# A change to a kernel

A Trainium2 kernel in raw Bass. Each change is traced through the code before it is run; then its result is given, and at the end why.

## The inputs

From the reference program:

~~~python
kernel_name = 'mk_macaron_d1_jaxref_r4_9a4957'
~~~

The reference program's inputs, by name, type and shape:

~~~text
L0_attn_x: float32 [4, 1024, 256]
L0_attn_ln_w: float32 [256]
L0_attn_ln_b: float32 [256]
L0_attn_W_in: float32 [256, 1120]
L0_attn_conv_w: float32 [4, 1, 544]
L0_attn_conv_b: float32 [544]
L0_attn_A_log: float32 [64]
L0_attn_Dp: float32 [64]
L0_attn_dt_bias: float32 [64]
L0_attn_rms_w: float32 [512]
L0_attn_W_out: float32 [512, 256]
L0_ffn_router_w: float32 [8, 256]
L0_ffn_w1: float32 [8, 256, 512]
L0_ffn_w2: float32 [8, 512, 256]
~~~

## The kernel

This version passes the check below. Parts that the changes do not touch are left out, as marked.

~~~python
import math
from contextlib import ExitStack
import concourse.bass as bass
from concourse import mybir
F32, F16, U8 = mybir.dt.float32, mybir.dt.float16, mybir.dt.uint8
U32, I32 = mybir.dt.uint32, mybir.dt.int32
ALU = mybir.AluOpType
ACT = mybir.ActivationFunctionType
AX = mybir.AxisListType
ds = bass.ds
P = 128
B, T, D = 4, 1024, 256
E, HID = 8, 512
QT = P // B
NT = B * T // P
KD, KH = D // P, HID // P
HT = NT // 2
UNIT = 64
CAP = UNIT * P
NS = 48
WSCALE = 64.0
WN = E * KD * HID
# ... lines 23 to 25 left out
DI, DS_, DC, NH = 512, 16, 4, 64
HP = DI // NH
NB = DI // P
C_ID, C_HALF, C_QM, C_IOTA, C_ECAP, C_TAB, C_OCT, C_TOK, C_PAD, C_UNIT = range(10)
GT_, NG = 4, 8
HG = NG // 2
PACK = 8
PHASES = (((4, 24), (6, 8), (8, 39)), ((3, 16), (5, 16), (6, 8), (8, 31)))
OLD = (4, 5)
TILES = (2 * NT * P + E * (P - 1)) // P
LT = -(-TILES // PACK) * PACK
# ... lines 37 to 49 left out
def settled(r):
    i = [groups for groups, _ in PHASES[r]].index(OLD[r]) + 1
    left = 2 * OLD[r] * GT_ + E - 1 - first_tile(r, i)
    for _, n in PHASES[r][i:-1]:
# ... lines 54 to 66 stand in the diff
A_LOG_MAX = 88.0
LOG1P = ((0.4144192636013031, -0.962152361869812, 0.0742628201842308),
         (0.45970457792282104, -0.6549577116966248, 0.5710303783416748),
# ... lines 70 to 73 left out
V_LNW, V_LNB, V_CW, V_CB, V_RMS, V_DTB, V_DP, V_AL = range(8)
# ... lines 75 to 78 left out
def slot_of(r, s):
    return r * LT + s
# ... lines 81 to 86 left out
def takes(r, s):
    return sum(1 for m in TILE_AT if m % NTAKE == 0 and m <= slot_of(r, s))
# ... lines 89 to 92 left out
    def link(self, ins):
        self.n += 1
        ins.then_inc(self.sem, 1)
        self.eng.wait_ge(self.sem, self.n)
def build(nc, a, out):
    with ExitStack() as ctx:
        def sb(name, shape, dt=F32):
            return ctx.enter_context(nc.sbuf_tensor(name, shape, dt))
        def sem(name):
            return ctx.enter_context(nc.semaphore(name))
        banks = [ctx.enter_context(nc.psum_tensor(f"bank{i}", [P, 512], F32)) for i in range(6)]
# ... lines 104 to 106 left out
        weights = sb("weights", [P, 4 * 2 * WN], U8)
        halves = [weights[:, i * 2 * WN:(i + 1) * 2 * WN].bitcast(F16) for i in range(4)]
        w1, w2 = dict(zip("hl", halves[0:2])), dict(zip("hl", halves[2:4]))
        X = sb("X", [P, NT * D])
# ... lines 111 to 113 left out
        def const(i, n=None):
            return cst[:, C_OFF[i]:C_OFF[i] + (n or C_W[i])]
        ident = const(C_ID)
        ident16, before16, ones16, upto16, past16, chunk16 = (cst16[:, i * P:(i + 1) * P] for i in range(6))
        mv = sb("mv", [P, 2 * NT])
        var = sb("var", [P, NT])
        rstd = sb("rstd", [P, NT])
        mhalf = sb("mhalf", [P, NT])
        disp = nc.dram_tensor("disp", (E * CAP + SPARE * P, ROW), F16, kind="Internal").ap()
        turned_y = nc.dram_tensor("turned_y", (2 * P, DI), F32, kind="Internal").ap()
        ychosen = nc.dram_tensor("ychosen", (2 * NT * P + 2 * P * LT, D), F32, kind="Internal").ap()
        arena = sb("arena", [P, ARENA])
        lake = sb("lake", [P, LAKE])
        used = [0]
        def carve(cols, dt=F32, rows=P, of=arena):
            n = cols * (1 if dt != F16 else 0) or cols // 2
            at, used[0] = used[0], used[0] + n
            assert used[0] <= (ARENA if of is arena else LAKE), used[0]
            v = of[0:rows, at:at + n]
            return v if dt == F32 else v.bitcast(dt)
# ... lines 134 to 137 left out
        drow32 = [carve(GT_ * ROW // 2, of=lake) for p in range(2)]
        xT = [carve(2 * 2 * D, F16, of=lake) for p in range(2)]
        drow32 += [carve(GT_ * ROW // 2, of=lake) for p in range(2)]
        drow = [t.bitcast(F16) for t in drow32]
# ... lines 142 to 145 left out
        ixf = sb("ixf", [P, 2 * GT_])
# ... lines 147 to 149 left out
        ed = [sb(f"ed{p}", [P, GT_]) for p in range(2)]
        den = sb("den", [P, GT_])
        rk = sb("rk", [P, GT_ * E])
        prod = sb("prod", [P, 2 * GT_ * E])
        counted = [sb(f"counted{p}", [P, E]) for p in range(2)]
# ... lines 155 to 162 stand in the diff
        nti = sb("nti", [P, 2 * E], I32)
        ntf = sb("ntf", [P, 2 * E])
        avail = sb("avail", [P, 2 * E])
# ... lines 166 to 173 left out
        tabe = sb("tabe", [P, LT])
        tabi = sb("tabi", [1, LT // 2], I32)
        octf = sb("octf", [1, NS + NS // PACK])
# ... lines 177 to 184 stand in the diff
        hl = [carve(HID, F16) for p in range(HB)]
        ysb = [carve(D) for p in range(YB)]
        experts_end = used[0]
# ... lines 188 to 195 stand in the diff
        bd = carve(NH * B * HP)
        GT = carve(DI)
        xo = [carve(D), sb("xo", [P, D])]
        used[0] = experts_end
        diagD = carve(DI)
        upto = carve(QT * P, F16)
# ... lines 202 to 245 left out
        def S(name):
            if name not in s:
                s[name] = sem(name)
            return s[name]
        def hold(eng, name):
            eng.sem_inc(S(f"held_{name}"), 1)
        def until(routing, label):
            for at in routing:
                if at == label:
                    return
        def Xk(k):
            return X[:, ds(k * D, D)] if not isinstance(k, int) else X[:, k * D:(k + 1) * D]
        def tail(t):
            return t[:, 2 * D:ROW].bitcast(F32)
        def row(t, k, n):
            return t[:, ds(k * n, n)]
        xv = a["x"].rearrange("b (k t) d -> k b t d", t=QT)
        ov = out.rearrange("b (k t) d -> k b t d", t=QT)
        NCHUNK = E
# ... lines 265 to 287 left out
        def weight_part(k):
            n, j = k // 2, k % 2
            w, at = (w1, w2)[n // NCHUNK], (n % NCHUNK) * 1024 + j * 512
            return n, w["h"][:, at:at + 512], w["l"][:, at:at + 512], stage[n % NSTAGE][:, j * 512:(j + 1) * 512]
        def split_high(act, k):
            n, hi, lo, raw = weight_part(k)
            act.wait_ge(S(f"stage_in{n % NSTAGE}"), 16 * (n // NSTAGE + 1))
            act.activation(hi, raw, ACT.Copy, scale=WSCALE).then_inc(S("high_done"), 1)
# ... lines 296 to 302 left out
        def route_dve(dve, r, chain):
            g0 = r * NG
            if r == 0:
# ... lines 306 to 308 left out
                dve.scalar_tensor_tensor(out=by_half[:, :, 1], in0=rw[:, :].rearrange("p (c e) -> p c e", e=E), scalar=WSCALE,
                                         in1=by_half[:, :, 0], op0=ALU.mult, op1=ALU.subtract).then_inc(S("rw_low"), 1)
            def start_count():
                dve.tensor_copy(counted[0][:, :], const(C_ECAP)).then_inc(S("counted"), 1)
            def stats(g):
# ... lines 314 to 324 left out
                dve.tensor_scalar(row(var, g, GT_), v, EPS, None, ALU.add).then_inc(S("var"), 1)
            def norm(g):
                dve.wait_ge(S("rstd"), g0 + g + 1)
# ... lines 328 to 334 left out
            def low(g):
                d = drow[g % HG].rearrange("p (j c) -> p j c", c=ROW)
                for h in range(2):
                    q = 2 * g0 + pair(g, h)
                    dve.wait_ge(S("hi"), q + 1)
                    dve.tensor_tensor(d[:, 2 * h:2 * h + 2, D:2 * D], xh[q % 4].rearrange("p (j c) -> p j c", c=D),
                                      d[:, 2 * h:2 * h + 2, 0:D], ALU.subtract).then_inc(S("lo"), 1)
            oh4 = oh[:, :].rearrange("p (j two e) -> p j two e", two=2, e=E)
            rk4 = rk[:, :].rearrange("p (j e) -> p j e", e=E)
            pr4 = prod[:, :].rearrange("p (j two e) -> p j two e", two=2, e=E)
            def choose(g):
                dve.wait_ge(S("logit_ps"), 2 * g0 + pair(g, 1) + 1)
# ... lines 347 to 352 left out
                dve.tensor_tensor(dm[g % 2][:, :], top[:, :, 1], top[:, :, 0], ALU.subtract).then_inc(S("dm"), 1)
# ... lines 354 to 357 left out
                chain.link(dve.tensor_tensor(oh[:, :].rearrange("p (c e) -> p c e", e=E),
                                          const(C_IOTA).unsqueeze(1).to_broadcast([P, 2 * GT_, E]),
                                          ixf[:, :].unsqueeze(2).to_broadcast([P, 2 * GT_, E]), ALU.is_equal))
                chain.link(dve.tensor_tensor(ohb[g % 2][:, :].rearrange("p (j e) -> p j e", e=E), oh4[:, :, 0], oh4[:, :, 1],
                                          ALU.add))
# ... lines 363 to 368 stand in the diff
                                          counted[p][:, :].unsqueeze(1).to_broadcast([P, GT_, E]), ALU.add))
# ... lines 370 to 390 stand in the diff
                two = groups > OLD[r]
                cols, j = -(-n // PACK) * PACK, 2 * E if two else E
                dve.wait_ge(S("counted"), r * (NG + 1) + groups + 1)
                chain.link(dve.tensor_tensor(cnt[:, 0:E], counted[groups % 2][:, :], const(C_ECAP), ALU.subtract))
                if last:
                    dve.tensor_copy(padi[:, :], counted[0][0:1, :]).then_inc(S("pad"), 1)
# ... lines 397 to 458 left out
            if r:
                dve.wait_ge(S("m_intra"), NT)
            norm(0)
            low(0)
            for g in range(NG):
# ... lines 464 to 476 left out
                if r == 0 and g == HG:
                    for k in range(2 * NCHUNK, 2 * NCHUNK + 6):
                        split_low(dve, k)
                if g + 1 < NG:
                    low(g + 1)
# ... lines 482 to 489 stand in the diff
                        split_low(dve, k)
                if r == 0 and g == HG:
# ... lines 492 to 494 left out
                    for late in range(HG + 2, NG):
                        stats(late)
                    yield ("stats", NG - 1)
# ... lines 498 to 504 stand in the diff
            if r == 0:
                act.wait_ge(S("const_in"), 48)
                by_half = rwf[:, :].rearrange("p (c two e) -> p c two e", two=2, e=E)
                act.activation(by_half[:, :, 0], rw[:, :].rearrange("p (c e) -> p c e", e=E), ACT.Copy, scale=WSCALE)\
                    .then_inc(S("rw_high"), 1)
            def turned_rows(g):
                for h in range(2):
# ... lines 512 to 515 left out
                    act.activation(xT[h][:, :], banks[h][:, :].bitcast(F16), ACT.Copy).then_inc(S("xt"), 1)
            def rows(g):
                d = drow[g % HG].rearrange("p (j c) -> p j c", c=ROW)
                if g0 + g >= HG:
                    act.wait_ge(S(f"scat_{g % HG}"), 16 * 2 * GT_ * ((g0 + g) // HG))
# ... lines 521 to 528 left out
            def ratio(g):
                act.wait_ge(S("dm"), g0 + g + 1)
                act.activation(ed[g % 2][:, :], dm[g % 2][:, :], ACT.Exp, scale=1.0 / WSCALE).then_inc(S("ed"), 1)
# ... lines 532 to 552 left out
        def route_pe(pe, r):
            g0 = r * NG
# ... lines 555 to 557 left out
            def turned_rows(g):
                for h in range(2):
# ... lines 560 to 563 left out
                    to = banks[h][:, :].bitcast(F16)
                    for x in range(2):
                        for c in range(2 * KD):
                            at = (2 * h + x) * ROW + c * P
# ... lines 568 to 570 left out
            def logits(g):
                for h in range(2):
                    q = 2 * g0 + pair(g, h)
                    pe.wait_ge(S("xt"), q + 1)
                    if g0 + g:
                        pe.wait_ge(S("ohb"), g0 + g)
# ... lines 577 to 583 left out
            def ranks(g):
                pe.wait_ge(S("ohb"), g0 + g + 1)
                if g0 + g:
                    pe.wait_ge(S("slot"), g0 + g)
                o, to = ohb[g % 2], rank_ps
# ... lines 589 to 597 left out
            for g in range(NG):
                ranks(g)
                yield ("ranks", g)
                if g == 0 and r:
                    pe.wait_ge(S("m_GT"), NT)
                    pe.wait_ge(S("m_x"), NT)
# ... lines 604 to 608 left out
        def route_pool(pool, r):
            g0 = r * NG
# ... lines 611 to 613 left out
            def power_of(g):
                pool.wait_ge(S("var"), g0 + g + 1)
                hold(pool, "pool")
                pool.tensor_tensor(row(rstd, g, GT_), row(var, g, GT_), row(mhalf, g, GT_), ALU.pow).then_inc(S("rstd"), 1)
            def spare():
                hold(pool, "pool")
                for i in range(SPARE):
                    pool.dma_start(disp[E * CAP + i * P:E * CAP + (i + 1) * P, :], zrow[:, :]).then_inc(S("spare"), 16)
            power_of(0)
            power_of(1)
            yield ("power", 1)
            if r == 0:
                pool.memset(zrow[:, :], 0.0).then_inc(S("zrow_set"), 1)
                pool.wait_ge(S("zrow_set"), 1)
                pool.wait_ge(S("const_in"), 48)
                hold(pool, "pool")
                pool.tensor_copy(tail(zrow)[:, 0:2], const(C_TOK)[:, 2 * NT:]).then_inc(S("zrow_set"), 1)
                pool.wait_ge(S("zrow_set"), 2)
                spare()
            for g in range(NG):
                if g + 2 < (NG if r else HG + 2):
                    power_of(g + 2)
                    yield ("power", g + 2)
                pool.wait_ge(S("slot"), g0 + g + 1)
                pool.wait_ge(S("lo"), 2 * g0 + pair(g, 1) + 1)
                pool.wait_ge(S("tok"), g0 + g + 1)
                hold(pool, "pool")
                for i in range(2 * GT_):
                    j = i // 2
                    pool.indirect_dma_start(disp, bass.IndirectOffsetOnAxis(ap=sloti[g % HG][:, i:i + 1], axis=0),
                                            drow[g % HG][:, j * ROW:(j + 1) * ROW], None).then_inc(S(f"scat_{g % HG}"), 16)
                    yield ("sent", g, i)
                if r == 0 and g == HG:
                    for late in range(HG + 2, NG):
                        power_of(late)
                    yield ("power", NG - 1)
        def pads(eng, r, experts):
            eng.wait_ge(S("zrow_set"), 2)
            eng.wait_ge(S("pad"), r + 1)
            for e in experts:
                at = eng.value_load(padi[0:1, e:e + 1], min_val=0, max_val=(E - 1) * CAP + NT * P)
                eng.dma_start(disp[ds(at, P), :], zrow[:, :]).then_inc(S("padded"), 16)
        def sent(eng, r, groups):
            for j in range(HG):
                uses = len(range(j, r * NG + groups, HG))
                if uses:
                    eng.wait_ge(S(f"scat_{j}"), 16 * 2 * GT_ * uses)
        def padded(eng, r):
            eng.wait_ge(S("padded"), 16 * E * (r + 1))
            eng.wait_ge(S("spare"), 16 * SPARE)
        COMBINE_AT, LOAD_AT, STORE_AT = 53, 57, 58
        EARLY = TILES - COMBINE_AT
# ... lines 666 to 673 left out
        def pool_tail(r, s):
            return s >= last_first(r) + XIN
        def rows_in(r, s):
            m = slot_of(r, s)
            return sum(16 if pool_tail(*TILE_AT[j]) else 32 for j in TILE_AT if j <= m and j % XIN == m % XIN)
        def tails_in(r, s):
# ... lines 680 to 686 stand in the diff
                i = phase_of(r, s)
                if s == first_tile(r, i):
# ... lines 689 to 691 left out
                at = first_row(sp, words, r, s)
# ... lines 693 to 698 left out
                was = before(XIN, r, s)
                if was:
                    sp.wait_ge(S("up"), number(*was) + 1)
                    sp.wait_ge(S("didx"), takes(*was))
                x = slot_of(r, s) % XIN
                sp.dma_start(xTh[x].rearrange("p (c t) -> p c t", t=P), disp[ds(at, P), 0:2 * D], transpose=True)\
                    .then_inc(S(f"xin_{x}"), 16)
                if not pool_tail(r, s):
                    sp.dma_start(xtail[x], disp[ds(at, P), 2 * D:ROW]).then_inc(S(f"xin_{x}"), 16)
                if s in SP_TURNS and r == 0:
                    until(turns, SP_TURNS[s])
                if r and s >= LOAD_AT:
                    if s == LOAD_AT:
                        all_stored(sp, number(r, settled(r)))
                    n = TILES - LOAD_AT
                    for k in range((s - LOAD_AT) * EARLY // n, (s - LOAD_AT + 1) * EARLY // n):
# ... lines 715 to 721 left out
        def experts_store(pool, r, routing, turns=()):
            until(routing, ("sent", 3, 2 * GT_ - 1) if r else ("power", NG - 1))
            words = {}
            for s in range(TILES):
                n = number(r, s)
                if s + XIN < TILES and pool_tail(r, s + XIN):
                    if s == last_first(r):
                        pool.wait_ge(S("table"), phase_no(r, len(PHASES[r]) - 1) + 1)
                        padded(pool, r)
                        sent(pool, r, NG)
                    at = first_row(pool, words, r, s + XIN)
                    pool.wait_ge(S("didx"), takes(*before(XIN, r, s + XIN)))
                    hold(pool, "pool")
                    x = slot_of(r, s + XIN) % XIN
                    pool.dma_start(xtail[x], disp[ds(at, P), 2 * D:ROW])\
                        .then_inc(S(f"tail_in{slot_of(r, s + XIN) // NTAKE % 2}"), 16)
                pool.wait_ge(S("didx"), takes(r, s))
                pool.wait_ge(S("ysb"), n + 1)
                hold(pool, "pool")
                place = slot_of(r, s) % NIDX
                pool.indirect_dma_start(ychosen, bass.IndirectOffsetOnAxis(ap=didx[:, place:place + 1], axis=0),
                                        ysb[n % YB][:, :], None).then_inc(S(f"yst_{n % YB}"), 16)
# ... lines 744 to 752 left out
        def experts_pe(pe, r, routing, turns=()):
            until(routing, ("logits", 4) if r else ("turned", 5))
            words = {}
# ... lines 756 to 774 left out
            def up(s):
                n, at = number(r, s), slot_of(r, s) % XIN
                pe.wait_ge(S(f"xin_{at}"), rows_in(r, s))
# ... lines 778 to 790 left out
            def down(s):
                n = number(r, s)
                pe.wait_ge(S("hl"), n + 1)
                if n >= 2:
                    pe.wait_ge(S("ysb"), n - 1)
# ... lines 796 to 815 left out
        def down_ps(n):
            return banks[4 + n % 2][:, 0:D]
        ACT_AT = ({1: ("rows", 6), 2: ("ratio", 5), 4: ("turned", 6), 8: ("rows", 7), 9: ("ratio", 6), 11: ("turned", 7),
                   14: ("ratio", 7)},
# ... lines 820 to 826 stand in the diff
            def relu(s):
                n = number(r, s)
# ... lines 829 to 833 left out
                act.activation(hr[n % 2][:, :], up_ps(n)[:, :], ACT.Relu, scale=1.0 / WSCALE).then_inc(S("hr"), 1)
# ... lines 835 to 838 left out
            def yout(s):
                n = number(r, s)
# ... lines 841 to 847 stand in the diff
                if s >= 2:
                    yout(s - 2)
                if s in ACT_AT[r]:
                    until(routing, ACT_AT[r][s])
                if s in ACT_TURNS and r == 0:
# ... lines 853 to 866 left out
        def experts_dve(dve, r, routing, chain, turns=()):
            def take(s0):
                w = min(NTAKE, TILES - s0)
                if pool_tail(r, s0):
                    dve.wait_ge(S(f"tail_in{slot_of(r, s0) // NTAKE % 2}"), tails_in(r, s0))
                for s in range(s0, s0 + w):
                    if not pool_tail(r, s):
                        dve.wait_ge(S(f"xin_{slot_of(r, s) % XIN}"), rows_in(r, s))
                    was = before(NIDX, r, s)
                    if was:
# ... lines 877 to 888 stand in the diff
                if n >= 2:
                    dve.wait_ge(S("hl"), n - 1)
                dve.tensor_tensor(hq[n % 2][:, :], hr[n % 2][:, :], hr[n % 2][:, :], ALU.mult).then_inc(S("hq"), 1)
# ... lines 892 to 895 left out
                dve.tensor_tensor(hl[n % HB][:, :], hq[n % 2][:, :], hh[n % HB][:, :], ALU.subtract).then_inc(S("hl"), 1)
            until(routing, ("place", 3) if r else ("split",))
            for s in range(TILES):
                low(number(r, s))
                if s % NTAKE == 1:
                    take(s - 1)
                if s in DVE_AT[r]:
                    until(routing, DVE_AT[r][s])
                if s in DVE_TURNS and r == 0:
# ... lines 905 to 934 stand in the diff
            for b in range(B):
                act.dma_start(out[b].rearrange("(k t) d -> t k d", t=QT)[:, g * n:(g + 1) * n, :],
                              X[b * QT:(b + 1) * QT, g * n * D:(g + 1) * n * D].rearrange("t (k d) -> t k d", d=D))\
# ... lines 938 to 956 left out
        def after(eng, name, count):
            if count > 0:
                eng.wait_ge(S(name), count)
        def inside(k):
            return 0 <= k < NT
# ... lines 962 to 969 left out
        def mamba_dve(dve, routing, chain):
# ... lines 971 to 976 left out
            for n in range(3):
# ... lines 978 to 981 left out
                dve.tensor_tensor(rest_of_bias[:, :], rest_of_bias[:, :], part, ALU.subtract).then_inc(S("m_one"), 1)
# ... lines 983 to 991 left out
            dve.tensor_scalar(negA[:, :], negA[:, :], -1.0, None, ALU.mult).then_inc(S("m_negA"), 1)
            dve.wait_ge(S("m_negA"), 1)
            def stats(k):
                dve.wait_ge(S("m_xsum"), 32 * (k + 1))
# ... lines 996 to 999 left out
                dve.tensor_scalar(ma[:, 9:10], ma[:, 7:8], 1.0 + EPS, EPS * EPS, ALU.mult, ALU.add).then_inc(S("m_va"), 1)
            def norm(k):
                dve.wait_ge(S("m_ra"), k + 1)
                after(dve, "m_xm", k)
                dve.tensor_scalar(xn[:, :], Xk(k), ma[:, 6:7], ma[:, 11:12], ALU.subtract, ALU.mult).then_inc(S("m_xn"), 1)
                dve.tensor_scalar(ma[:, 12:13], ma[:, 10:11], 1.0, None, ALU.add).then_inc(S("m_shift"), 1)
# ... lines 1006 to 1130 left out
        def mamba_pool(pool, routing):
# ... lines 1132 to 1146 left out
            def add_out(k):
                pool.wait_ge(S("m_x"), k + 1)
                pool.wait_ge(S("m_xm"), k + 1)
                pool.dma_start(Xk(k), xo[k % 2][:, :], accum_op=ALU.add).then_inc(S("m_xout"), 16)
            def add_carried(k):
                pool.wait_ge(S("m_yd"), k + 1)
                pool.wait_ge(S("m_yi"), k + 1)
                pool.dma_start(yi[k % 2][:, :], yc[:, :], accum_op=ALU.add).then_inc(S("m_car"), 16)
            def add_state(k):
                pool.wait_ge(S("m_hn"), k + 1)
                pool.wait_ge(S("m_Hd"), k + 1)
                pool.dma_start(Hs[:, :], hn[:, :], accum_op=ALU.add).then_inc(S("m_state"), 16)
            def add_turned(k):
                p = k % 2
                pool.wait_ge(S("m_yw"), 64 * (k + 1))
# ... lines 1162 to 1170 stand in the diff
                if inside(i + 3):
                    add_choice(i + 3, 0)
                    yield ("choice", i + 3, 0)
# ... lines 1174 to 1190 left out
                if i == NT:
                    until(routing, ("sent", 0, 2 * GT_ - 1))
# ... lines 1193 to 1201 stand in the diff
                sp.wait_ge(S("m_dtx"), k + 1)
                after(sp, "m_intra", k)
# ... lines 1204 to 1206 left out
            def move(k):
# ... lines 1208 to 1211 left out
                for j in range(4):
                    sp.dma_start(whole.rearrange("(b t) (j c) -> j t b c", b=B, j=4)[j],
                                 y1[j * QT:(j + 1) * QT, :].rearrange("t (b c) -> t b c", b=B)).then_inc(S("m_yw"), 16)
            yield from mamba_load(sp)
# ... lines 1216 to 1230 stand in the diff
            act.wait_ge(S("m_in"), 16 * 6)
            act.wait_ge(S("m_alog"), 2)
            act.activation(negA[:, :], negA[:, :], ACT.Exp).then_inc(S("m_expA"), 1)
            act.wait_ge(S("table"), len(PHASES[0]))
# ... lines 1235 to 1246 stand in the diff
                act.activation(ee[:, :], sums_ps, ACT.Exp, scale=1.0 / ASCALE).then_inc(S("m_ee"), 1)
            def decays(k, g):
# ... lines 1249 to 1256 left out
            def turned_gate(k):
                act.wait_ge(S("m_GTp"), k + 1)
                after(act, "m_o", k)
                act.activation(GT[:, :], banks[1][:, :], ACT.Copy).then_inc(S("m_GT"), 1)
            def gate_in(k):
# ... lines 1262 to 1264 left out
                act.activation(tz[:, :], banks[3][:, :], ACT.Tanh, scale=0.5).then_inc(S("m_tz"), 1)
            def shifted(k):
                act.wait_ge(S("m_shift"), 2 * (k + 1))
                act.activation(Xk(k), Xk(k), ACT.Identity, scale=ma[:, 12:13], bias=ma[:, 13:14]).then_inc(S("m_xm"), 1)
            def normed(k):
                act.wait_ge(S("m_xT"), k + 1)
                after(act, "m_z", k - 1)
                for c in range(KD):
                    m = act.activation(xnT[k % 2][:, c * P:(c + 1) * P], banks[0][:, c * P:(c + 1) * P], ACT.Identity,
                                       scale=vc(V_LNW, c, 1), bias=vc(V_LNB, c, 1))
                m.then_inc(S("m_xnT"), 1)
            def out_of_heads(k):
                after(act, "m_yw", 64 * k)
                act.wait_ge(S("m_intra"), k + 1)
                act.activation(y1[:, :].rearrange("t (b r e) -> t r b e", b=B, e=HP),
                               banks[6][:, :].rearrange("t (r b e) -> t r b e", b=B, e=HP), ACT.Copy).then_inc(S("m_y1"), 1)
            def tanh_conv(k):
# ... lines 1282 to 1285 left out
                act.activation(th[:, :], cv[k % 2][:, :], ACT.Tanh, scale=0.5).then_inc(S("m_th"), 1)
            def steps(k):
# ... lines 1288 to 1290 left out
                act.activation(v_[:, :], v_ps, ACT.Copy).then_inc(S("m_v"), 1)
                act.wait_ge(S("m_abs"), 2 * k + 1)
                act.activation(e_[:, :], vabs[:, :], ACT.Exp, scale=-1.0).then_inc(S("m_abs"), 1)
            def factors(k):
# ... lines 1295 to 1304 left out
            def channels_bc(k):
# ... lines 1306 to 1310 left out
                act.activation(taps(p, DC - 1, QT)[:, NB], banks[2][:, 0:P].rearrange("p (b t) -> p b t", t=QT),
                               ACT.Copy).then_inc(S("m_Ub"), 1)
            def channels(k):
# ... lines 1314 to 1317 left out
                for j in range(NB):
                    act.activation(cv[p][:, j * P:(j + 1) * P], banks[1][:, j * P:(j + 1) * P], ACT.Identity,
                                   scale=vc(V_CW, j * DC + DC - 1, 1), bias=vc(V_CB, j, 1))
                act.activation(taps(p, DC - 1, QT)[:, 0:NB], banks[1][:, :].rearrange("p (j b t) -> p j b t", b=B, t=QT),
                               ACT.Copy).then_inc(S("m_U"), 1)
            def high_log(k):
                act.wait_ge(S("m_log"), k + 1)
                after(act, "m_Lp", 4 * (k - 1))
                act.activation(a16[k % 2][:, 0:NH], a_[:, :], ACT.Copy).then_inc(S("m_high"), 1)
            def spread_c(k):
                act.wait_ge(S("m_g"), k + 1)
                after(act, "m_inter", k - 1)
                act.activation(cm[k % 2][:, :], bc[k % 2][B * DS_:, :], ACT.Copy).then_inc(S("m_cm"), 1)
            def finish(k):
# ... lines 1332 to 1334 left out
                act.activation(xo[k % 2][:, :], banks[5][:, 0:D], ACT.Identity, scale=mss[:, 2:3]).then_inc(S("m_x"), 1)
            def skipped(k):
                act.wait_ge(S("m_xdp"), k + 1)
                after(act, "m_G", k - 1)
                act.activation(yi[k % 2][:, :], banks[3][:, :], ACT.Copy).then_inc(S("m_yd"), 1)
            def state(k):
                act.wait_ge(S("m_sp"), k + 1)
                after(act, "m_state", 16 * k)
                act.activation(hn[:, :], banks[7][:, 0:DI // 2], ACT.Copy).then_inc(S("m_hn"), 1)
            def turned_b(k):
                act.wait_ge(S("m_cbp"), k + 1)
                act.wait_ge(S("m_cb"), k + 1)
                act.activation(bt[k % 2][:, :], bt_ps, ACT.Copy).then_inc(S("m_bt"), 1)
            for i in range(FIRST, LAST):
                if inside(i):
# ... lines 1350 to 1358 stand in the diff
                    decays(i, 3)
                if inside(i - 1):
# ... lines 1361 to 1610 left out
def constants():
# ... lines 1612 to 1614 left out
    same = p // QT == q // QT
    parts = {
        C_ID: p == q,
        C_HALF: np.where(p < B * DS_, 0.25, 0.5) * (p % (B * DS_) // DS_ == q // QT),
        C_QM: p % QT <= np.arange(QT)[None, :],
        C_IOTA: np.broadcast_to(np.arange(E)[None, :], (P, E)),
# ... lines 1621 to 1627 stand in the diff
    }
    c32 = np.concatenate([np.asarray(parts[i], np.float32) for i in range(len(C_W))], axis=1)
    c16 = np.concatenate([p == q, p < q, np.ones((P, P), bool), same & (p <= q), same & (p > q),
                          p // QT == q % (B * DS_) // DS_], axis=1).astype(np.float16)
    s_, t = np.arange(P)[None, None, :], np.arange(QT)[None, :, None]
    r_ = np.arange(P)[:, None, None]
    upto = (r_ // QT == s_ // QT) & (r_ > s_) & (r_ % QT <= t)
    return np.ascontiguousarray(c32), c16, upto.reshape(P, QT * P).astype(np.float16)
def kernel(**inputs):
# ... lines 1637 to 1640 left out
    c32, c16, upto = constants()
# ... lines 1642 to 1664 left out
~~~

## The check

Each version is built for the chip and then run in the instruction-level simulator with its race detector on. The run must end, and the outputs must be finite and agree with the reference within bounds. A version can fail by a data race, a semaphore race, a deadlock, NaN or inf, wrong values, a read of memory that it has not written, or a refusal by the build. The simulator fills memory that was never written with NaN and refuses most reads of bytes that still belong to an earlier tile. The race detector takes semaphore waits and drains, with what follows from them, as order. Queue order serves between TensorE's matmuls and transposes, except in the row-tile case below; on another engine it does not order a compute instruction's write after an earlier compute instruction's read, whatever the distance. It also counts as data races, when nothing orders them, two engines on one PSUM bank and 32-partition quadrant, reads included; two matmuls from different row tiles of one tiling mode into one bank and quadrant; and two Pool instructions in which different Q7 cores both read or both write the same 16 partitions, the cores being counted from each operand's start partition. A wait on an engine's compute instruction covers its earlier compute instructions. Most reads of SBUF or PSUM bytes last written under another tensor's name are refused, padding included.

## Change 1, to the kernel above

~~~diff
--- before.py
+++ after.py
@@ -54,13 +54,14 @@
         left -= min(max(left - E, 0), n)
     return last_first(r) + left
 XIN, YB, HB = 8, 3, 3
-ROW = 2 * D + 6
+TAIL = 5
+ROW = 2 * D + 2 * TAIL
 SPARE = TILES - 2 * NT
 NTAKE = 4
 NIDX, NYL = 20, 8
 NSTAGE = 8
 XTH_FREE = 2 * (NSTAGE + 3)
-ARENA, LAKE = 8984, 8952
+ARENA, LAKE = 9000, 8952
 CLAMP = -110.0
 DOWN = 2.0 ** -20
 ASCALE = 128.0
@@ -155,8 +156,8 @@
         slotf = sb("slotf", [P, 2 * GT_])
         sloti = [sb(f"sloti{p}", [P, 2 * GT_], U32) for p in range(4)]
         didx = sb("didx", [P, NIDX], U32)
-        place = [sb(f"place{p}", [P, 3 * NTAKE]) for p in range(2)]
-        wts = sb("wts", [P, 2 * NT])
+        place = [sb(f"place{p}", [P, 4 * NTAKE]) for p in range(2)]
+        share = sb("share", [P, NIDX])
         zrow = sb("zrow", [P, ROW], F16)
         cnt = sb("cnt", [P, 2 * E])
         padi = sb("padi", [1, E], I32)
@@ -177,8 +178,8 @@
         octi = sb("octi", [1, LT // PACK], I32)
         used[0] = 0
         xTh = [carve(4 * P, F16) for p in range(XIN)]
-        tails = carve(XIN * 3)
-        xtail = [tails[:, p * 3:(p + 1) * 3].bitcast(F16) for p in range(XIN)]
+        tails = carve(XIN * TAIL)
+        xtail = [tails[:, p * TAIL:(p + 1) * TAIL].bitcast(F16) for p in range(XIN)]
         hr = [carve(HID) for p in range(2)]
         hq = [carve(HID) for p in range(2)]
         hh = [carve(HID, F16) for p in range(HB)]
@@ -188,8 +189,8 @@
         used[0] = 0
         stage = [carve(1024) for p in range(NSTAGE)]
         used[0] = 0
-        yl = [carve(2 * D, of=lake) for p in range(NYL)]
-        yg = [sb(f"yg{p}", [P, 2 * D]) for p in range(2)]
+        yls = carve(NYL * 2 * D, of=lake)
+        yl = [yls[:, p * 2 * D:(p + 1) * 2 * D] for p in range(NYL)]
         st = sb("st", [P, 6 * GT_])
         used[0] = 0
         R = carve(NH * QT)
@@ -363,6 +364,9 @@
                 dve.sem_inc(S("ohb"), 1)
             def place_rows(g):
                 p, ranks = g % 2, rank_ps
+                words = drow32[g % HG].rearrange("p (j c) -> p j c", c=ROW // 2)
+                dve.wait_ge(S("ed"), g0 + g + 1)
+                dve.tensor_scalar(den[:, :], ed[p][:, :], 1.0, 2.0 * WSCALE, ALU.add, ALU.mult)
                 dve.wait_ge(S("rank_ps"), g0 + g + 1)
                 dve.wait_ge(S("counted"), r * (NG + 1) + g + 1)
                 chain.link(dve.tensor_tensor(rk4, ranks[:, 0:GT_ * E].rearrange("p (j e) -> p j e", e=E),
@@ -370,21 +374,14 @@
                 dve.tensor_tensor(counted[1 - p][:, :], counted[p][:, :], ranks[:, GT_ * E:(GT_ + 1) * E], ALU.add)\
                     .then_inc(S("counted"), 1)
                 for x in range(2):
-                    m = dve.tensor_tensor(pr4[:, :, x], oh4[:, :, x], rk4, ALU.mult)
-                chain.link(m)
-                chain.link(dve.tensor_reduce(slotf[:, :], prod[:, :].rearrange("p (c e) -> p c e", e=E), AX.X, ALU.add))
+                    dve.tensor_tensor(pr4[:, :, x], oh4[:, :, x], rk4, ALU.mult)
                 if g0 + g >= HG:
                     dve.wait_ge(S(f"scat_{g % HG}"), 16 * 2 * GT_ * ((g0 + g) // HG))
-                first = drow32[g % HG].rearrange("p (j c) -> p j c", c=ROW // 2)[:, :, D + 2]
-                chain.link(dve.tensor_copy(first, ixf[:, :].rearrange("p (j two) -> p j two", two=2)[:, :, 0]))
+                chain.link(dve.reciprocal(words[:, :, D + 3], den[:, :]))
+                dve.tensor_tensor(words[:, :, D + 4], words[:, :, D + 3], ed[p][:, :], ALU.mult)
+                dve.tensor_copy(words[:, :, D + 2], ixf[:, :].rearrange("p (j two) -> p j two", two=2)[:, :, 0])
+                chain.link(dve.tensor_reduce(slotf[:, :], prod[:, :].rearrange("p (c e) -> p c e", e=E), AX.X, ALU.add))
                 dve.tensor_copy(sloti[g % HG][:, :], slotf[:, :]).then_inc(S("slot"), 1)
-            def weights_of(g):
-                p = g % 2
-                dve.wait_ge(S("ed"), g0 + g + 1)
-                wt = wts[:, :].rearrange("p (k two) -> p k two", two=2)[:, g * GT_:(g + 1) * GT_]
-                chain.link(dve.tensor_scalar(den[:, :], ed[p][:, :], 1.0, 2.0 * WSCALE, ALU.add, ALU.mult))
-                chain.link(dve.reciprocal(wt[:, :, 0], den[:, :]))
-                dve.tensor_tensor(wt[:, :, 1], wt[:, :, 0], ed[p][:, :], ALU.mult).then_inc(S("wts"), 1)
             def table(i):
                 groups, n = PHASES[r][i]
                 last, at = groups == NG, first_tile(r, i)
@@ -482,8 +479,6 @@
                     yield ("low", g + 1)
                 if not ahead:
                     place_rows(g)
-                if g:
-                    weights_of(g - 1)
                 yield ("place", g)
                 if r == 0 and g < HG:
                     for k in range(g * 4, g * 4 + 4):
@@ -498,7 +493,6 @@
                 for i, (groups, _) in enumerate(PHASES[r]):
                     if groups == g + 1:
                         yield from table(i)
-            weights_of(NG - 1)
         logit_ps, rank_ps = banks[2][:, 0:GT_ * 2 * E], banks[3][:, 0:(GT_ + 1) * E]
         def route_act(act, r):
             g0 = r * NG
@@ -680,7 +674,7 @@
             b = slot_of(r, s) // NTAKE
             return sum(16 for j in TILE_AT if j // NTAKE <= b and j // NTAKE % 2 == b % 2 and pool_tail(*TILE_AT[j]))
         SP_TURNS = {26: ("weights", "wo"), 28: ("weights", "wz"), 30: ("weights", "wx"), 32: ("weights", "wbc"), 33: ("weights", "wdt"),
-                    34: ("weights", None), 50: ("load", 0), 51: ("load", 1), 58: ("load", 2), 66: ("load", 3)}
+                    34: ("weights", None)}
         def experts_sync(sp, r, turns=()):
             words = {}
             for s in range(TILES):
@@ -820,7 +814,7 @@
                   {1: ("rows", 5), 2: ("ratio", 4), 4: ("turned", 5), 9: ("rows", 6), 10: ("ratio", 5), 11: ("turned", 6),
                    15: ("rows", 7), 16: ("ratio", 6), 17: ("turned", 7), 20: ("ratio", 7)})
         PADS_AT = (20, 28)
-        ACT_TURNS = {44: ("setup",), 50: ("choices", 0), 52: ("choices", 1), 59: ("shifted", 0), 61: ("normed", 0), 64: ("factors", 0),
+        ACT_TURNS = {44: ("setup",), 59: ("shifted", 0), 61: ("normed", 0), 64: ("factors", 0),
                      65: ("channels", 0), 67: ("high", 0), 70: ("sums", 0), 73: ("shifted", 1), 75: ("normed", 1), 77: ("tanh", 0)}
         def experts_act(act, r, routing, turns=()):
             until(routing, ("turned", 4) if r else ("turned", 5))
@@ -841,7 +835,9 @@
                 act.wait_ge(S("down"), n + 1)
                 if n >= YB:
                     act.wait_ge(S(f"yst_{n % YB}"), 16 * (n // YB))
-                act.activation(ysb[n % YB][:, :], down_ps(n), ACT.Copy).then_inc(S("ysb"), 1)
+                act.wait_ge(S("didx"), takes(r, s))
+                place = slot_of(r, s) % NIDX
+                act.activation(ysb[n % YB][:, :], down_ps(n), ACT.Identity, scale=share[:, place:place + 1]).then_inc(S("ysb"), 1)
             for s in range(TILES + 2):
                 if s < TILES:
                     relu(s)
@@ -877,12 +873,14 @@
                         n = number(*was)
                         dve.wait_ge(S(f"yst_{n % YB}"), 16 * (n // YB + 1))
                 m = slot_of(r, s0)
-                x = tails.rearrange("p (s c) -> p s c", c=3)[:, m % XIN:m % XIN + w]
+                x = tails.rearrange("p (s c) -> p s c", c=TAIL)[:, m % XIN:m % XIN + w]
                 pl = place[m // NTAKE % 2]
-                other, at, pad = pl[:, 0:w], pl[:, NTAKE:NTAKE + w], pl[:, 2 * NTAKE:2 * NTAKE + w]
-                chain.link(dve.tensor_tensor(other, x[:, :, 2], tabe[:, s0:s0 + w], ALU.not_equal))
-                chain.link(dve.tensor_tensor(at, x[:, :, 0], other, ALU.add))
+                same, at, pad, first = (pl[:, i * NTAKE:i * NTAKE + w] for i in range(4))
+                chain.link(dve.tensor_tensor(same, x[:, :, 2], tabe[:, s0:s0 + w], ALU.is_equal))
+                dve.tensor_tensor(at, x[:, :, 0], same, ALU.subtract)
+                dve.tensor_tensor(first, x[:, :, 3], same, ALU.mult)
                 chain.link(dve.tensor_tensor(pad, x[:, :, 1], const(C_PAD)[:, s0:s0 + w], ALU.mult))
+                dve.tensor_tensor(share[:, m % NIDX:m % NIDX + w], first, x[:, :, 4], ALU.max)
                 dve.tensor_tensor(didx[:, m % NIDX:m % NIDX + w], at, pad, ALU.add).then_inc(S("didx"), 1)
             def low(n):
                 dve.wait_ge(S("hr"), n + 1)
@@ -905,30 +903,33 @@
                     until(turns, DVE_TURNS[s])
                 if r and s >= COMBINE_AT:
                     combine(dve, s - COMBINE_AT)
-        def chosen(k):
+        def both_chosen(k):
             return ychosen[ds(k * (2 * P), 2 * P), :].rearrange("(p j) d -> p (j d)", j=2)
+        def chosen(k, j):
+            return ychosen[k * 2 * P:(k + 1) * 2 * P, :].rearrange("(p j) d -> j p d", j=2)[j]
         def all_stored(eng, tiles):
             for p in range(YB):
                 eng.wait_ge(S(f"yst_{p}"), 16 * len(range(p, tiles, YB)))
         def combine_load(sp, k):
             if k >= NYL:
                 sp.wait_ge(S("yl_used"), k - NYL + 1)
-            sp.dma_start(yl[k % NYL], chosen(k)).then_inc(S(f"yl_{k % NYL}"), 16)
+            sp.dma_start(yl[k % NYL], both_chosen(k)).then_inc(S(f"yl_{k % NYL}"), 16)
         def combine_sync(sp):
             all_stored(sp, 2 * TILES)
             for k in range(EARLY, NT):
                 combine_load(sp, k)
-        def combine(dve, k):
-            y = yl[k % NYL]
-            dve.wait_ge(S(f"yl_{k % NYL}"), 16 * (k // NYL + 1))
-            dve.scalar_tensor_tensor(out=Xk(k), in0=y[:, 0:D], scalar=row(wts, 2 * k, 1), in1=Xk(k),
-                                     op0=ALU.mult, op1=ALU.add).then_inc(S("xhalf"), 1)
-            dve.wait_ge(S("xhalf"), k + 1)
-            dve.scalar_tensor_tensor(out=Xk(k), in0=y[:, D:2 * D], scalar=row(wts, 2 * k + 1, 1), in1=Xk(k),
-                                     op0=ALU.mult, op1=ALU.add).then_inc(S("yl_used"), 1)
+        def combine(dve, k, n=1):
+            m = k % NYL
+            for i in range(k, k + n):
+                dve.wait_ge(S(f"yl_{i % NYL}"), 16 * (i // NYL + 1))
+            y = yls[:, m * 2 * D:(m + n) * 2 * D].rearrange("p (k two d) -> p k two d", two=2, d=D)
+            to = X[:, k * D:(k + n) * D].rearrange("p (k d) -> p k d", d=D)
+            dve.tensor_tensor(to, to, y[:, :, 0], ALU.add).then_inc(S("xhalf"), n)
+            dve.wait_ge(S("xhalf"), k + n)
+            dve.tensor_tensor(to, to, y[:, :, 1], ALU.add).then_inc(S("yl_used"), n)
         def combine_dve(dve):
-            for k in range(EARLY, NT):
-                combine(dve, k)
+            for k in range(EARLY, NT, 2):
+                combine(dve, k, 2)
         def store_rows(act, g):
             n = NT // 8
             act.wait_ge(S("yl_used"), n * (g + 1))
@@ -1162,9 +1163,10 @@
                 pool.wait_ge(S("m_car"), 16 * (k + 1))
                 pool.dma_start(yi[p][:, :], turned_y[p * P:(p + 1) * P, :], accum_op=ALU.add).then_inc(S("m_sum"), 16)
             def add_choice(k, j):
-                pool.wait_ge(S("m_yg"), 2 * k + j + 1)
+                if k == 0 and j == 0:
+                    all_stored(pool, settled(0))
                 after(pool, "m_xsum", 16 * (2 * k + j))
-                pool.dma_start(Xk(k), yg[k % 2][:, j * D:(j + 1) * D], accum_op=ALU.add).then_inc(S("m_xsum"), 16)
+                pool.dma_start(Xk(k), chosen(k, j), accum_op=ALU.add).then_inc(S("m_xsum"), 16)
             for i in range(FIRST, LAST):
                 if inside(i):
                     add_carried(i)
@@ -1193,9 +1195,6 @@
                 if inside(i - 1):
                     add_out(i - 1)
         def mamba_sync(sp):
-            def load(k):
-                after(sp, "m_xsum", 32 * (k - 1))
-                sp.dma_start(yg[k % 2][:, :], chosen(k)).then_inc(S(f"yg_{k % 2}"), 16)
             def spread(k):
                 if k == 0:
                     sp.wait_ge(S("m_zeroed"), 2)
@@ -1216,15 +1215,11 @@
             sp.wait_ge(S("stage_used"), 4 * NCHUNK)
             yield ("weights", None)
             sp.dma_start(upto[:, :], a["upto"]).then_inc(S("m_upto"), 16)
-            all_stored(sp, settled(0))
             for i in range(FIRST, LAST):
                 if i == OVER:
                     all_stored(sp, TILES)
                 if inside(i):
                     move(i)
-                if inside(i + 5):
-                    load(i + 5)
-                    yield ("load", i + 5)
                 if inside(i + 1):
                     spread(i + 1)
         def mamba_act(act, routing):
@@ -1235,12 +1230,6 @@
             for j in range(HG):
                 act.wait_ge(S(f"scat_{j}"), 16 * 2 * GT_ * 2)
             yield ("setup",)
-            def choices(k):
-                p = k % 2
-                act.wait_ge(S(f"yg_{p}"), 16 * (k // 2 + 1))
-                for j in range(2):
-                    act.activation(yg[p][:, j * D:(j + 1) * D], yg[p][:, j * D:(j + 1) * D], ACT.Identity,
-                                   scale=row(wts, 2 * k + j, 1)).then_inc(S("m_yg"), 1)
             def sums(k):
                 act.wait_ge(S("m_ep"), k + 1)
                 after(act, "m_Hd", k)
@@ -1350,9 +1339,6 @@
                     skipped(i)
                     decays(i, 0)
                     decays(i, 1)
-                if inside(i + 4):
-                    choices(i + 4)
-                    yield ("choices", i + 4)
                 if inside(i):
                     state(i)
                     decays(i, 2)
@@ -1621,7 +1607,7 @@
         C_ECAP: np.broadcast_to(CAP * np.arange(E)[None, :], (P, E)),
         C_TAB: np.broadcast_to(np.arange(NS)[None, :], (P, NS)),
         C_OCT: np.broadcast_to(float(E) ** (np.arange(NS)[None, :] % PACK), (P, NS)),
-        C_TOK: np.stack([2 * (p + P * np.arange(NT + 1)[None, :]), (p >= 0) & (np.arange(NT + 1)[None, :] == NT)],
+        C_TOK: np.stack([2 * (p + P * np.arange(NT + 1)[None, :]) + 1, (p >= 0) & (np.arange(NT + 1)[None, :] == NT)],
                         axis=2).reshape(P, -1),
         C_PAD: np.broadcast_to(2 * P * np.arange(LT)[None, :], (P, LT)),
         C_UNIT: np.broadcast_to(UNIT * np.arange(E + 1)[None, :], (P, E + 1)),
~~~

### Trace

1. Diff inventory, in order.
- ROW goes from 518 to 522 halves, with TAIL 5; ARENA goes from 8984 to 9000; LAKE is unchanged.
- `place` gets 4*NTAKE columns; `wts` is replaced by `share` [P,20].
- `tails` has five words per slot.
- `yg` goes; `yls` is one carve.
- `place_rows` waits `ed` and writes words D+3 and D+4; `weights_of` goes.
- SP and ACT turns for load and choices go.
- `yout` waits `didx` and scales by `share`.
- `take` is rewritten.
- `combine` becomes adds, n=1 or 2.
- `add_choice` reads `ychosen` directly; SP `load` and ACT `choices` go.
- C_TOK gains 1.

2. Arena space. xTh 8*256=2048, tails 40, hr 1024, hq 1024, hh 768, hl 768 and ysb 768 give 6440. diagD 512 and upto 32*128/2=2048 bring it to 9000, exactly ARENA. The old sum was 8984, so +16 is right. SBUF as a whole shrinks, because `yg` freed 4096 bytes per partition.

3. Lake space. Each `drow32` grows from 1036 to 1044 words, +32 over four. Printed pieces: 4176+1024=5200. The carves around them are left out. Does the 8952 assert fire? No printed line shows routing as the user that fills LAKE, so no refusal can be established. The mamba overlays of the lake are unprinted as well.

4. Arena aliases. R covers 0..2048, exactly xTh. bd 2048..4096 touches tails, hr and hq before and after. GT 4096..4608 touches hq and hh, and xo 4608..4864 touches hh, both times. Stage edges at 3072, 4096, 5120 and 6144 still cut hr[1], hq[1], hl[0] and ysb[1]. The same buffers overlap, so no new unguarded pair appears.

5. `place_rows` on VectorE. `den` is written unlinked, but the `rk4` link follows, so its wait covers `den` before `reciprocal`. `prod` is covered by the link on `reciprocal`, and that link also orders D+3 before the D+4 multiply. D+4 and D+2 precede the linked reduce, and `slot` comes last. The `scat` wait precedes every write of `words`. Pool scatters after `slot`, so all five tail words are written. The output is fp32 in SBUF, which is legal.

6. Row values. First-choice weight is w0=1/(128(1+ed)); second is w0*ed. dm is second minus first, so ed≤1. In the first expert's tile same=1 and max(w0,w1)=w0. Elsewhere max(0,w1)=w1. Place: token+1-same gives 2t for the first choice and 2t+1 for the second, as before. Pad rows carry zero weights from `zrow`; their place is 2(p+4096)+1-same plus the pad term, equal to the old value. Values hold.

7. `take` ordering. `same` is linked; `at`, `first` and `pad` are covered by the link on `pad`; `share` precedes the `didx` instruction. A wait on `didx` therefore covers `share`. The tail buffer is now read in `share`, later than before; SP and Pool refill it only after `didx` takes, which closes that reuse. `pl` returns two takes later, past the intermediate links. The last r=0 take, m=68, uses place[1] and columns 8..10; m=72 uses place[0] and columns 12..15.

8. `share` reuse. ACT reads column slot%20. Slot m+20 overwrites it after `take` waits `yst` of that old tile; that store waited `ysb`, whose increment is on the ACT read. Ordered. The scale is a [P,1] operand, legal for ScalarE.

9. Can `yout` waiting `didx` lock? yout(0) runs at ACT s=2; take(0) runs at VectorE s=1 after low(1). take(12) is at VectorE s=13, yout(12) at ACT s=14. take(68) is at s=69, yout(68) at s=70. take(s0) needs xin of s0+3, whose buffer waits only up and didx of s0-5. Pool tails for s0+3 follow the store of s0-6. No cycle.

10. The new `ed` wait in `place_rows`. Before experts(0) ACT reaches ("turned", 5), past ratio(4). Before experts(1) it reaches ("turned", 4), past ratio(3), and VectorE needs ("place", 3). Inside r=0, ratio 5, 6 and 7 sit at ACT s=2, 9 and 14. place(5) must be at VectorE s≥1, place(6) at s≥7, place(7) at s≥13 (yout(12) needs take(12)). DVE_AT is left out. Old code already forces choose(7) to lie no later than about 14, and placement follows choosing; tightness remains but no printed line breaks it.

11. `ed` reuse. The reads of ed(g) now come earlier than in `weights_of`, and the following reduce link closes them before any later `dm`.

12. Removed SP loads. The `upto` DMA, formerly forced by the turn at s=50, now follows experts_sync(0). Could PE wait for `m_upto` while SP waits for PE? SP at s=70 needs up(62). The segment sums that `upto` suits also use a16; ACT's high(0) is at s=67, after relu(67), hence after up(67). A PE wait beside that use would be satisfiable. PE's actual wait line is left out.

13. `add_choice`. settled(0): left=2*4*4+7-24=15, less min(max(15-8,0),8)=7 gives 8; 32+8=40 tiles. Had Pool issued 40 stores by then? The old choice 0 needed `m_yg` from ACT s=50, after yout(48), which needed the store of 45. The Pool turn is thus past 45, so no self-lock.

14. Tokens k≥16 need all 71 tiles, yet `add_choice` itself waits only for 40. add_choice(16) runs at i=13. SP waits all_stored(TILES) at OVER; old load(16) at i=11 required OVER≤11. `add_turned` waits `m_yw` 64*(k+1) from SP's move; by i=13 Pool should have passed k=12, whose move follows that SP wait. The exact `add_turned` call is unprinted, but this chain gives the order transitively.

15. X hazards. Each accumulate waits for the preceding 16 of `m_xsum`. Reads of `ychosen` finish before stats, and Pool later waits `m_xm` in `add_out`, so r=1 stores follow. Accumulation is issued from GpSimd, as the Trainium skill's DMA page requires, with fp32 on both sides.

16. `combine`. Early k=0..17 use n=1. Later k=18,20,...,30 give m=2,4,6,0,2,4,6, never past 8. The `xhalf` wait is k+n: 20 for k=18, 32 for k=30. `yl_used` rises to k+n, and SP for k=26 wants 19, met by 20. The increment by 2 departs from the Trainium skill's "compute semaphores by 1"; no printed builder check decides it, and the counting itself is exact.

17. Weighing. No fault follows from the printed lines. Left-out risks are the lake layout, DVE_AT against ratio(g), and the increment of 2. The riskiest new access is Pool's direct read of `ychosen` for k≥16, closed by `all_stored(sp, TILES)` through `m_yw`. A pass is the forecast, with a deadlock the main alternative.

Verdict before the run: it passes the check (chance of passing: 72 in 100).

### Result

The version produced NaN or inf.

~~~text
NonfiniteError: zrow has 8 nonfinite elements, 0.011973180076628351%
~~~

## Trying a fix

The message counts 8 nonfinite elements in `zrow`; 8 of 128*522 halves is the printed 0.01197 percent. `zrow` is sent as F16, but `tail(zrow)` holds fp32 words. Change 1 made the pad token 8193+2p. Its low half is (2p+1)<<10 modulo 65536, and its fp16 exponent is all ones when p mod 16 is 15: eight partitions. Even tokens leave bit 10 clear. Real odd tokens, at most 8191, also leave it clear. The same slip waits in words D+3 and D+4: an fp32 weight has an arbitrary low half, which the scatter and the tail loads read as F16. A repair that leaves the row travelling as F16 must carry halves that are finite as fp16. Even tokens return, with the 1 added in `take`. Each unscaled weight travels as a high and a low fp16 in its old word, which keeps the row size and nearly all precision.

~~~diff
--- before.py
+++ after.py
@@ -157,6 +157,7 @@
         sloti = [sb(f"sloti{p}", [P, 2 * GT_], U32) for p in range(4)]
         didx = sb("didx", [P, NIDX], U32)
-        place = [sb(f"place{p}", [P, 4 * NTAKE]) for p in range(2)]
+        place = [sb(f"place{p}", [P, 6 * NTAKE]) for p in range(2)]
         share = sb("share", [P, NIDX])
+        wts = sb("wts", [P, 2 * GT_])
         zrow = sb("zrow", [P, ROW], F16)
         cnt = sb("cnt", [P, 2 * E])
@@ -367,5 +368,7 @@
                 words = drow32[g % HG].rearrange("p (j c) -> p j c", c=ROW // 2)
                 dve.wait_ge(S("ed"), g0 + g + 1)
-                dve.tensor_scalar(den[:, :], ed[p][:, :], 1.0, 2.0 * WSCALE, ALU.add, ALU.mult)
+                parts = drow[g % HG].rearrange("p (j c) -> p j c", c=ROW)
+                wt = wts[:, :].rearrange("p (j two) -> p j two", two=2)
+                dve.tensor_scalar(den[:, :], ed[p][:, :], 1.0, None, ALU.add)
                 dve.wait_ge(S("rank_ps"), g0 + g + 1)
                 dve.wait_ge(S("counted"), r * (NG + 1) + g + 1)
@@ -378,6 +381,11 @@
                 if g0 + g >= HG:
                     dve.wait_ge(S(f"scat_{g % HG}"), 16 * 2 * GT_ * ((g0 + g) // HG))
-                chain.link(dve.reciprocal(words[:, :, D + 3], den[:, :]))
-                dve.tensor_tensor(words[:, :, D + 4], words[:, :, D + 3], ed[p][:, :], ALU.mult)
+                chain.link(dve.reciprocal(wt[:, :, 0], den[:, :]))
+                chain.link(dve.tensor_tensor(wt[:, :, 1], wt[:, :, 0], ed[p][:, :], ALU.mult))
+                for x in range(2):
+                    m = dve.tensor_copy(parts[:, :, 2 * D + 6 + 2 * x], wt[:, :, x])
+                chain.link(m)
+                for x in range(2):
+                    dve.tensor_tensor(parts[:, :, 2 * D + 7 + 2 * x], wt[:, :, x], parts[:, :, 2 * D + 6 + 2 * x], ALU.subtract)
                 dve.tensor_copy(words[:, :, D + 2], ixf[:, :].rearrange("p (j two) -> p j two", two=2)[:, :, 0])
                 chain.link(dve.tensor_reduce(slotf[:, :], prod[:, :].rearrange("p (c e) -> p c e", e=E), AX.X, ALU.add))
@@ -876,10 +884,14 @@
                 x = tails.rearrange("p (s c) -> p s c", c=TAIL)[:, m % XIN:m % XIN + w]
                 pl = place[m // NTAKE % 2]
-                same, at, pad, first = (pl[:, i * NTAKE:i * NTAKE + w] for i in range(4))
+                same, at, pad, first, one, two = (pl[:, i * NTAKE:i * NTAKE + w] for i in range(6))
+                parts = tails.bitcast(F16).rearrange("p (s c) -> p s c", c=2 * TAIL)[:, m % XIN:m % XIN + w]
+                dve.tensor_tensor(one, parts[:, :, 6], parts[:, :, 7], ALU.add)
+                dve.tensor_tensor(two, parts[:, :, 8], parts[:, :, 9], ALU.add)
                 chain.link(dve.tensor_tensor(same, x[:, :, 2], tabe[:, s0:s0 + w], ALU.is_equal))
-                dve.tensor_tensor(at, x[:, :, 0], same, ALU.subtract)
-                dve.tensor_tensor(first, x[:, :, 3], same, ALU.mult)
+                dve.scalar_tensor_tensor(out=at, in0=x[:, :, 0], scalar=1.0, in1=same, op0=ALU.add, op1=ALU.subtract)
+                dve.scalar_tensor_tensor(out=first, in0=one, scalar=0.5 / WSCALE, in1=same, op0=ALU.mult, op1=ALU.mult)
                 chain.link(dve.tensor_tensor(pad, x[:, :, 1], const(C_PAD)[:, s0:s0 + w], ALU.mult))
-                dve.tensor_tensor(share[:, m % NIDX:m % NIDX + w], first, x[:, :, 4], ALU.max)
+                dve.scalar_tensor_tensor(out=share[:, m % NIDX:m % NIDX + w], in0=two, scalar=0.5 / WSCALE, in1=first,
+                                         op0=ALU.mult, op1=ALU.max)
                 dve.tensor_tensor(didx[:, m % NIDX:m % NIDX + w], at, pad, ALU.add).then_inc(S("didx"), 1)
             def low(n):
@@ -1608,5 +1620,5 @@
         C_TAB: np.broadcast_to(np.arange(NS)[None, :], (P, NS)),
         C_OCT: np.broadcast_to(float(E) ** (np.arange(NS)[None, :] % PACK), (P, NS)),
-        C_TOK: np.stack([2 * (p + P * np.arange(NT + 1)[None, :]) + 1, (p >= 0) & (np.arange(NT + 1)[None, :] == NT)],
+        C_TOK: np.stack([2 * (p + P * np.arange(NT + 1)[None, :]), (p >= 0) & (np.arange(NT + 1)[None, :] == NT)],
                         axis=2).reshape(P, -1),
         C_PAD: np.broadcast_to(2 * P * np.arange(LT)[None, :], (P, LT)),
~~~

Every transported half is now a finite fp16: tokens are even, flags and expert numbers are small integers, and weights are split values of at most 1. Links order the fp32 weights before the high halves and those before the low ones; the reduce link closes them before `slot`. The sums in `take` precede its links. Scratch adds 96 bytes per partition against 4096 freed. The main risks are faults the first stop hid: the `ed` wait, direct choice reads and increments of 2. Chance of passing: 70 in 100.

The patched version deadlocked.

~~~text
DeadlockException: Deadlock detected!
simulate(): machine quiescent with 5 timeline(s) still parked — deadlock:
  Core 0: ACT waits for PE, PE waits for SP, SP waits for DVE, DVE waits for ACT.
  Core 0: ACT is stuck at I-4342 (EventSemaphore, just before kernel.py:836): up (Sem131) is 61 and must be >= 62. PE I-22360 (Matmult, kernel.py:790) would add 1, but comes 33 instructions after I-22310, where PE is stuck; 80 more instructions would add to it.
  Core 0: PE is stuck at I-22310 (EventSemaphore, just before kernel.py:1473): m_upto (Sem138) is 0 and must be >= 16. SP I-1554 (DMACopy, kernel.py:1229) would add 16, but comes 14 instructions after I-35757, where SP is stuck.
[cut]
~~~

### A second try, on top of the first

The nonfinite fault no longer shows; the run now stops in a deadlock that it hid, or that was left unexamined. PE waits for `m_upto`, which is 0 and must be 16, and has 33 instructions to go before the matmul that would raise `up` from 61 to 62 for ACT. The only DMA that feeds `m_upto` is in `mamba_sync`, behind `yield ("weights", None)`, and SP is stuck 14 instructions before it. Change 1 cut `50: ("load", 0)` from `SP_TURNS`. That turn had resumed the generator past the `upto` DMA; now 34 stops before it, so it follows all of `experts_sync(0)`. SP there waits for DVE, DVE for ACT, ACT for PE. The message is cut; which semaphores SP and DVE await is not shown. A repair can issue `upto` inside the expert loop again, as at 50, without the deleted loads.

~~~diff
--- before.py
+++ after.py
@@ -683,5 +683,5 @@
             return sum(16 for j in TILE_AT if j // NTAKE <= b and j // NTAKE % 2 == b % 2 and pool_tail(*TILE_AT[j]))
         SP_TURNS = {26: ("weights", "wo"), 28: ("weights", "wz"), 30: ("weights", "wx"), 32: ("weights", "wbc"), 33: ("weights", "wdt"),
-                    34: ("weights", None)}
+                    34: ("weights", None), 50: ("upto",)}
         def experts_sync(sp, r, turns=()):
             words = {}
@@ -1228,4 +1228,5 @@
             yield ("weights", None)
             sp.dma_start(upto[:, :], a["upto"]).then_inc(S("m_upto"), 16)
+            yield ("upto",)
             for i in range(FIRST, LAST):
                 if i == OVER:
~~~

At s=50 SP resumes past ("weights", None), issues `upto` and stops at the new yield, so PE's wait can end before `up` must reach 62. The `stage_used` wait still stands before the DMA, which guards the arena bytes shared with `stage`, and no other mamba work moves forward. The old turns 51, 58 and 66 did nothing but loads. Left as risks are the direct accumulate from `ychosen`, the `combine` increments of 2 and the numeric bounds, none of which this run reached in full. Chance of passing: 74 in 100.

The patched version passed the check.

The run confirms the two patches together. The split weights ran without the early `upto` only as far as the deadlock, and nothing was run on a chip. The last patch cures the deadlock: the DMA is issued before the wait on it can close a cycle. The first only quiets a finiteness test over bytes that a copy merely moves. It gives up the full fp32 weights and the `C_TOK` gain, and adds VectorE work in `place_rows` and `take`.

## Why change 1 failed

The rule of the first stop is inferred from the message, which names `zrow` and a count that fits its halves but no instruction: the checker judges what a DMA reads as values of the operand's dtype, here F16. The passing kernel was protected by its even pad tokens and by keeping weights out of the row.

By the Trainium skill's DMA page a DMA casts only when source and destination dtypes differ or the destination is float32r. These were F16 to F16 copies, the transposing load takes only `0:2 * D`, and VectorE reads `tails` as fp32. A chip would not be harmed by this.

The second rule is queue order: an engine that is blocked on a wait issues nothing that stands behind it. A load whose completion another engine needs must stand ahead of every wait that depends, through any chain, on that engine getting past its wait for that load. The deleted turn had placed the load so, as a side effect of its label.

The trace in hindsight. Step 6 compared places and shares by their fp32 meaning alone and closed with "Values hold." No step asked under which dtype the words travel, although `zrow = sb("zrow", [P, ROW], F16)`, the `bitcast(F32)` in `tail` and the F16 `disp` are printed. Step 5's new weight words in `drow` called for the same question.

Step 12 asked the right question, whether PE could wait for `m_upto` while SP waits for PE. It then tied the PE wait to `high(0)` at s=67, which was a guess at a left-out line. The second run has PE at that wait with `up` at 61, so it comes before up(61) is done. Step 17 then left this risk off its list, although it named a deadlock as the main alternative.

The risks that step 17 ranked (lake layout, `DVE_AT` against the ratios, the increment by 2) all stand in the patched version, which passed.

To carry over. When a change alters fp32 words that are stored or moved through an fp16-typed tensor, split the new values into halves and test each for exponent 31, because this checker judges finiteness in the operand's dtype even where the copy only moves bytes. When it deletes a turn of a generator, list every instruction that the turn also issued, and find who waits for each.
